# A change to a kernel

A Trainium2 kernel in raw Bass. Each change is traced through the code before it is run; then its result is given, and at the end why.

## The inputs

From the reference program:

~~~python
kernel_name = 'mk_dlrm_tower_d1_rec_r8_466c62'
~~~

The reference program's inputs, by name, type and shape:

~~~text
dense_ctx: float32 [512, 16]
ids: int32 [512, 32]
tbl_0: float32 [125000, 64]
tbl_1: float32 [125000, 64]
tbl_2: float32 [125000, 64]
tbl_3: float32 [1000, 64]
tbl_4: float32 [12500, 64]
tbl_5: float32 [12500, 64]
tbl_6: float32 [1250, 64]
tbl_7: float32 [12500, 64]
tbl_8: float32 [1250, 64]
tbl_9: float32 [1000, 64]
tbl_10: float32 [1000, 64]
tbl_11: float32 [1000, 64]
tbl_12: float32 [12500, 64]
tbl_13: float32 [1250, 64]
tbl_14: float32 [1250, 64]
tbl_15: float32 [1250, 64]
tbl_16: float32 [1000, 64]
tbl_17: float32 [12500, 64]
tbl_18: float32 [12500, 64]
tbl_19: float32 [12500, 64]
tbl_20: float32 [1250, 64]
tbl_21: float32 [1250, 64]
tbl_22: float32 [1250, 64]
tbl_23: float32 [1250, 64]
tbl_24: float32 [1000, 64]
tbl_25: float32 [1250, 64]
tbl_26: float32 [1250, 64]
tbl_27: float32 [1000, 64]
tbl_28: float32 [1000, 64]
tbl_29: float32 [1250, 64]
tbl_30: float32 [1250, 64]
tbl_31: float32 [1250, 64]
W_top1: float32 [208, 512]
b_top1: float32 [512]
W_top2: float32 [512, 256]
b_top2: float32 [256]
W_top3: float32 [256, 1]
L0_rec_w0: float32 [128, 1024]
L0_rec_b0: float32 [128]
L0_rec_w1: float32 [128, 2048]
L0_rec_b1: float32 [128]
~~~

## The kernel

This version passes the check below.

~~~python
from contextlib import ExitStack
import concourse.bass as bass
from concourse import mybir
import numpy as np
F32 = mybir.dt.float32
F32R = mybir.dt.float32r
I32 = mybir.dt.int32
ALU = mybir.AluOpType
ACT = mybir.ActivationFunctionType
AX_X = mybir.AxisListType.X
P = 128
B, F, D = 512, 32, 64
H = 64
NC = B // P
NS = 8
N = NS * D
G = B // NS
GC = P // NS
T = 4
LAST = G - 1
REPEATS = 5
LAYER_2 = "ACBD"
HALF = dict(A=0, C=0, B=1, D=1)
SWAP = dict(A=0, C=1, B=0, D=1)
ZF, ZS = 5, 3
def mode(unit):
    name, g = unit
    if name in "PD":
        return "F"
    if g == LAST and name != "A":
        return "F" if name == "B" else "V"
    if name == "A" and g < 11 and g % 2:
        return "F"
    if name == "C" and g < 11:
        return "P" if g % 2 else "V"
    if name == "C" and g < 43:
        return "V" if g % 3 == 0 else "P"
    return "P"
FIRST_BATCHES = [(0, 0, 12), (0, 12, 12), (0, 24, 6), (0, 30, 2)]
PER_PERIOD = [[3] * 10 + [2], [2] * 16, [2] * 16]
LATER_BATCHES = [(c, sum(PER_PERIOD[c - 1][:i]), n) for c in range(1, NC) for i, n in enumerate(PER_PERIOD[c - 1])]
BATCHES = FIRST_BATCHES + LATER_BATCHES
BATCH_SEMS = 4
STORES = [sum(min(m, REPEATS) for b, _, m in BATCHES if b == c) for c in range(NC)]
def gathered_count(n):
    return 16 * sum(BATCHES[i][2] for i in range(n % BATCH_SEMS, n + 1, BATCH_SEMS))
def batch_of(g):
    return len(FIRST_BATCHES) + g if g < len(LATER_BATCHES) else None
def period(g):
    if g < 0:
        return [("P", 0)]
    return [u for u in [("A", g), ("P", g + 1), ("C", g), ("B", g), ("D", g)] if u[1] < G]
UNITS = [u for g in range(-1, G) for u in period(g)]
WHOLE = [u for u in UNITS if mode(u) == "F"]
SPLIT = [u for u in UNITS if mode(u) != "F"]
LOW = {m: [u for u in SPLIT if mode(u) == m] for m in "PV"}
NTH = {u: i + 1 for i, u in enumerate(UNITS)}
NTH_WHOLE = {u: i + 1 for i, u in enumerate(WHOLE)}
NTH_SPLIT = {u: i + 1 for i, u in enumerate(SPLIT)}
NTH_LOW = {u: i + 1 for m in "PV" for i, u in enumerate(LOW[m])}
WHOLE_NAMES = "PABD"
SPLIT_NAMES = "ACB"
def slot(u):
    return (NTH[u] - 1) % ZF
def split_slot(u):
    return (NTH_SPLIT[u] - 1) % ZS
def closing(g):
    if mode(("B", g)) != "F":
        return ("B", g)
    return ("C", g) if mode(("C", g)) != "F" else ("D", g)
def view(t, offset, dims):
    whole = t[:]
    return bass.AP(tensor=whole.tensor, offset=offset, ap=[list(whole.ap[0])] + [list(d) for d in dims])
def dlrm_tower(nc, dense_ctx, ids, tables, W_top1, b_top1, W_top2, b_top2, W_top3, w0, b0, w1, b1,
               eye, out):
    with ExitStack() as ctx:
        def sb(name, shape, dt=F32):
            return ctx.enter_context(nc.sbuf_tensor(name, shape, dt))
        def ps(name, shape):
            return ctx.enter_context(nc.psum_tensor(name, shape, F32))
        def sem(name):
            return ctx.enter_context(nc.semaphore(name))
        emb = sb("emb", [P, 2, F, D])
        idx = sb("idx", [P, NC, F], I32)
        wh = sb("wh", [P, len(SPLIT_NAMES), T, P], F32R)
        wl = sb("wl", [P, len(SPLIT_NAMES), T, P], F32R)
        wf = sb("wf", [P, len(WHOLE_NAMES), T, P])
        wSf = sb("wSf", [P, P])
        wS = sb("wS", [P, P], F32R)
        ident = sb("ident", [P, P])
        bias0 = sb("bias0", [P, 1])
        bias1 = sb("bias1", [P, 1])
        xs = sb("xs", [P, 3 * T + 2, N])
        zf = sb("zf", [P, ZF, T, N])
        zh = sb("zh", [P, ZS, T, N], F32R)
        zl = sb("zl", [P, ZS, T, N], F32R)
        zS = sb("zS", [P, N], F32R)
        zd = sb("zd", [P, B])
        zsum2 = sb("zsum2", [P, B])
        wt1a = sb("wt1a", [P, B])
        wt1b = sb("wt1b", [P, B])
        wt2 = sb("wt2", [P, 4, 256])
        wt3 = sb("wt3", [P, 2])
        bt1 = sb("bt1", [P, 4])
        bt2 = sb("bt2", [P, 2])
        dense = sb("dense", [P, NC, 16])
        xd = [xs[:, 0:T], xs[:, T:2 * T]]
        xe = xs[:, 2 * T:3 * T]
        x0 = xs[:, 3 * T]
        xt = xs[:, 3 * T + 1]
        xs_flat = xs[:].rearrange("p t n -> p (t n)")
        w0_twice = xs_flat[:, 0:2048]
        w0_ext = xs_flat[:, 2048:4096]
        w1_nat = xs_flat[:, 4096:6144]
        zf_flat = zf[:].rearrange("p a t n -> p (a t n)")
        w1_ext = zf_flat[:, 0:4096]
        sym = zf_flat[:, 4096:4096 + 512]
        sym16 = zf_flat[:, 4608:4608 + 128]
        w1_rot = zf_flat[:, 5120:5120 + 2048]
        emb_flat = emb[:].rearrange("p c f d -> p (c f d)")
        act1 = emb_flat[:, 0:2048].rearrange("p (m n) -> p m n", m=4)
        act2 = emb_flat[:, 2048:3072].rearrange("p (m n) -> p m n", m=2)
        yrow = emb_flat[0:1, 3072:3584]
        py1 = ps("py1", [P, 2, N])
        py2 = ps("py2", [P, 2, N])
        hid = ps("hid", [P, 2, N])
        px0 = ps("px0", [P, N])
        pzS = ps("pzS", [P, N])
        banks = [py1[:, 0], py2[:, 0], py2[:, 1], hid[:, 0], hid[:, 1]]
        top1 = [hid[:, 0], hid[:, 1], px0[:], py1[:, 0]]
        top2 = [pzS[:], py1[:, 1]]
        x_dram = nc.dram_tensor("x_dram", [NC, REPEATS * F, P * D], F32, kind="Internal")
        ids_in, consts_in, cin_in, top_in = sem("ids_in"), sem("consts_in"), sem("cin_in"), sem("top_in")
        gathered = [sem("gathered%d" % i) for i in range(BATCH_SEMS)]
        x_stored = [sem("x_stored%d" % c) for c in range(NC)]
        cleared, w_doubled, w_turned = sem("cleared"), sem("w_doubled"), sem("w_turned")
        w_high, w_low, s_low, dense_turned = sem("w_high"), sem("w_low"), sem("s_low"), sem("dense_turned")
        x0_in, xt_in, xe_in = sem("x0_in"), sem("xt_in"), sem("xe_in")
        xd_in = [sem("xd_in0"), sem("xd_in1")]
        x0_ready = sem("x0_ready")
        mult, hi, used_whole, used_split = sem("mult"), sem("hi"), sem("used_whole"), sem("used_split")
        lo = dict(V=sem("lo_v"), P=sem("lo_p"))
        s_mult, s_hi, s_lo = sem("s_mult"), sem("s_hi"), sem("s_lo")
        y1_ready, straight, swapped = sem("y1_ready"), sem("straight"), sem("swapped")
        dir1_ready, dir2_ready = sem("dir1_ready"), sem("dir2_ready")
        sum1_done, sum2_done = sem("sum1_done"), sem("sum2_done")
        top_mm, top_act = sem("top_mm"), sem("top_act")
        y_ready, y_out = sem("y_ready"), sem("y_out")
        def need_low(eng, u):
            eng.wait_ge(lo[mode(u)], NTH_LOW[u])
        def need_used(eng, u):
            if mode(u) == "F":
                eng.wait_ge(used_whole, NTH_WHOLE[u])
            else:
                eng.wait_ge(used_split, NTH_SPLIT[u])
        block = ctx.enter_context(nc.Block())
        @block.sync
        def _(sp):
            sp.dma_start(idx[:], ids.rearrange("(c p) f -> p c f", p=P)).then_inc(ids_in, 16)
            sp.dma_start(ident[:], eye).then_inc(consts_in, 16)
            sp.dma_start(w0_twice[:, 0:1024], w0).then_inc(cin_in, 16)
            sp.dma_start(w0_twice[:, 1024:2048], w0).then_inc(cin_in, 16)
            sp.dma_start(w1_nat, w1).then_inc(cin_in, 16)
            sp.dma_start(bias0[:], b0.rearrange("(p a) -> p a", a=1)).then_inc(consts_in, 16)
            sp.dma_start(bias1[:], b1.rearrange("(p a) -> p a", a=1)).then_inc(consts_in, 16)
            sp.dma_start(wt1a[H:P, :], W_top1[0:H, :]).then_inc(top_in, 16)
            sp.dma_start(wt1b[:], W_top1[H:H + P, :]).then_inc(top_in, 16)
            sp.dma_start(wt2[:], W_top2.rearrange("(k p) n -> p k n", p=P)).then_inc(top_in, 16)
            sp.dma_start(wt3[:], W_top3.rearrange("(k p) n -> p (k n)", p=P), allow_slow_non_contiguous=True).then_inc(top_in, 16)
            sp.dma_start(bt1[:], b_top1.rearrange("(k p) -> p k", p=P), allow_slow_non_contiguous=True).then_inc(top_in, 16)
            sp.dma_start(bt2[:], b_top2.rearrange("(k p) -> p k", p=P), allow_slow_non_contiguous=True).then_inc(top_in, 16)
            sp.dma_start(dense[:], dense_ctx.rearrange("(c p) n -> p c n", p=P)).then_inc(top_in, 16)
            sp.wait_ge(cleared, 2)
            sp.dma_start(wt1a[0:16, :], W_top1[H + P:H + P + 16, :]).then_inc(top_in, 16)
            def store_batch(n):
                c, f, m = BATCHES[n]
                sp.wait_ge(gathered[n % BATCH_SEMS], gathered_count(n))
                if m < REPEATS:
                    for i in range(m):
                        dst = x_dram[c, f + i:f + i + 1, :]
                        sp.dma_start(bass.AP(tensor=dst.tensor, offset=dst.offset, ap=[[D, P], [F * P * D, REPEATS], [1, D]]),
                                     view(emb, (c % 2 * F + f + i) * D, [[0, REPEATS], [1, D]])).then_inc(x_stored[c], 16)
                else:
                    for i in range(REPEATS):
                        dst = x_dram[c, i * F + f:i * F + f + 1, :]
                        sp.dma_start(bass.AP(tensor=dst.tensor, offset=dst.offset, ap=[[D, P], [P * D, m], [1, D]]),
                                     emb[:, c % 2, f:f + m, :]).then_inc(x_stored[c], 16)
            def rows(k, r):
                return x_dram[k // GC, r:r + 1, N * (k % GC):N * (k % GC) + N]
            def run_of_rows(k, r):
                src = rows(k, r)
                return bass.AP(tensor=src.tensor, offset=src.offset, ap=[[P * D, P], [1, N]])
            def block_rows(k, j, t):
                src = rows(k, 4 * t + j)
                return bass.AP(tensor=src.tensor, offset=src.offset, ap=[[P * D, F], [4 * P * D, T], [1, N]])
            def load_x0(k):
                if k % GC == 0:
                    sp.wait_ge(x_stored[k // GC], 16 * STORES[k // GC])
                if k >= 1:
                    sp.wait_ge(x0_ready, k)
                sp.dma_start(x0, run_of_rows(k, 0)).then_inc(x0_in, 16)
            def load_xt(k):
                if k >= 1:
                    sp.wait_ge(s_mult, k)
                sp.dma_start(xt, run_of_rows(k, 16)).then_inc(xt_in, 16)
            def load_xd(k):
                if k >= 2:
                    sp.wait_ge(mult, NTH["C", k - 2])
                for j in (0, 2, 1, 3):
                    sp.dma_start(xd[k % 2][F * j:F * j + F], block_rows(k, j, 0)).then_inc(xd_in[k % 2], 16)
            def load_xe(k):
                if k >= 1:
                    sp.wait_ge(mult, NTH["D", k - 1])
                for j in (0, 2, 1, 3):
                    sp.dma_start(xe[F * j:F * j + F], block_rows(k, j, T)).then_inc(xe_in, 16)
            for n in range(len(FIRST_BATCHES)):
                store_batch(n)
            sp.wait_ge(w_turned, 6)
            load_x0(0)
            load_xd(0)
            load_xt(0)
            load_xd(1)
            load_x0(1)
            load_xt(1)
            load_xe(0)
            for g in range(G):
                if g + 2 < G:
                    load_x0(g + 2)
                    load_xt(g + 2)
                    load_xd(g + 2)
                if g >= 1 and batch_of(g - 1) is not None:
                    store_batch(batch_of(g - 1))
                if g + 1 < G:
                    load_xe(g + 1)
            sp.wait_ge(y_ready, 1)
            sp.dma_start(out.rearrange("b a -> a b"), yrow).then_inc(y_out, 16)
            sp.wait_ge(y_out, 16)
        @block.gpsimd
        def _(pool):
            pool.wait_ge(ids_in, 16)
            def gather(n, i):
                c, first, m = BATCHES[n]
                if i >= m:
                    return
                f = first + i
                if i == 0 and c >= 2:
                    pool.wait_ge(x_stored[c - 2], 16 * STORES[c - 2])
                if i == 0 and n >= BATCH_SEMS:
                    pool.wait_ge(gathered[n % BATCH_SEMS], gathered_count(n - BATCH_SEMS))
                pool.indirect_dma_start(
                    out=emb[:, c % 2, f, :], out_offset=None, in_=tables[f],
                    in_offset=bass.IndirectOffsetOnAxis(ap=idx[:, c, f:f + 1], axis=0),
                ).then_inc(gathered[n % BATCH_SEMS], 16)
            def low(u):
                if mode(u) != "P":
                    return
                s, q = slot(u), split_slot(u)
                pool.wait_ge(hi, NTH_SPLIT[u])
                pool.tensor_tensor(zl[:, q], zf[:, s], zh[:, q].bitcast(F32), ALU.subtract).then_inc(lo["P"], 1)
            for n, (_, _, m) in enumerate(FIRST_BATCHES):
                for i in range(m):
                    gather(n, i)
            for g in range(G):
                n = batch_of(g)
                low(("A", g))
                if n is not None:
                    gather(n, 0)
                low(("C", g))
                if n is not None:
                    gather(n, 1)
                low(("B", g))
                if n is not None:
                    gather(n, 2)
        @block.scalar
        def _(act):
            for b, name in enumerate("PACBD"):
                act.wait_ge(w_turned, b + 1)
                if name in WHOLE_NAMES:
                    act.activation(wf[:, WHOLE_NAMES.index(name)].rearrange("p t n -> p (t n)"), banks[b], ACT.Copy).then_inc(w_high, 1)
                if name in SPLIT_NAMES:
                    act.activation(wh[:, SPLIT_NAMES.index(name)].rearrange("p t n -> p (t n)"), banks[b], ACT.Copy).then_inc(w_high, 1)
            act.wait_ge(w_turned, 6)
            act.activation(wS[:], pzS[:, 0:P], ACT.Copy).then_inc(w_high, 1)
            act.activation(wSf[:], pzS[:, 0:P], ACT.Copy).then_inc(w_high, 1)
            act.wait_ge(consts_in, 48)
            def copy_x0(k):
                act.wait_ge(x0_in, 16 * (k + 1))
                if k == 0:
                    act.wait_ge(s_low, 3)
                else:
                    act.wait_ge(s_mult, k)
                act.activation(px0[:], x0, ACT.Copy).then_inc(x0_ready, 1)
            def high(u):
                if mode(u) == "F":
                    return
                s, q, i = slot(u), split_slot(u), NTH_SPLIT[u]
                act.wait_ge(mult, NTH[u])
                if i > ZS:
                    act.wait_ge(used_split, i - ZS)
                act.activation(zh[:, q], zf[:, s], ACT.Copy).then_inc(hi, 1)
            def high_s(k):
                act.wait_ge(s_mult, k + 1)
                if k >= 1:
                    act.wait_ge(y1_ready, k)
                act.activation(zS[:], pzS[:], ACT.Copy).then_inc(s_hi, 1)
            def finish_straight(k):
                act.wait_ge(y1_ready, k + 1)
                if k >= 1:
                    act.wait_ge(mult, NTH["B", k - 1])
                else:
                    act.wait_ge(w_low, 3)
                act.activation(hid[0:H, 0], py1[0:H, k % 2], ACT.Relu, bias=bias0[0:H]).then_inc(straight, 1)
                act.activation(hid[H:P, 0], py1[0:H, k % 2], ACT.Relu, bias=bias0[0:H]).then_inc(straight, 1)
            def finish_dir1(k):
                act.activation(py1[H:P, k % 2], py1[H:P, k % 2], ACT.Relu, bias=bias0[H:P]).then_inc(dir1_ready, 1)
            def finish_swapped(k):
                if k >= 1:
                    act.wait_ge(mult, NTH["D", k - 1])
                act.activation(hid[0:F, 1], py1[F:H, k % 2], ACT.Relu, bias=bias0[F:H]).then_inc(swapped, 1)
                act.activation(hid[F:H, 1], py1[0:F, k % 2], ACT.Relu, bias=bias0[0:F]).then_inc(swapped, 1)
                act.wait_ge(swapped, 3 * k + 2)
                act.activation(hid[H:P, 1], hid[0:H, 1], ACT.Copy).then_inc(swapped, 1)
            def finish_2(g):
                need_used(act, closing(g))
                act.activation(py2[:, g % 2], py2[:, g % 2], ACT.Relu, bias=bias1[:]).then_inc(dir2_ready, 1)
            copy_x0(0)
            high_s(0)
            copy_x0(1)
            finish_straight(0)
            finish_dir1(0)
            finish_swapped(0)
            for g in range(G):
                high(("A", g))
                if g + 1 < G:
                    high_s(g + 1)
                    if g + 2 < G:
                        copy_x0(g + 2)
                high(("C", g))
                if g >= 1:
                    finish_2(g - 1)
                high(("B", g))
                if g + 1 < G:
                    finish_straight(g + 1)
                    finish_dir1(g + 1)
                    finish_swapped(g + 1)
            finish_2(LAST)
            for m in range(4):
                act.wait_ge(top_mm, m + 1)
                act.activation(act1[:, m], top1[m], ACT.Relu, bias=bt1[:, m:m + 1]).then_inc(top_act, 1)
            for m in range(2):
                act.wait_ge(top_mm, 4 + m + 1)
                act.activation(act2[:, m], top2[m], ACT.Relu, bias=bt2[:, m:m + 1]).then_inc(top_act, 1)
            act.wait_ge(top_mm, 7)
            act.activation(yrow, py2[0:1, 0], ACT.Copy).then_inc(y_ready, 1)
        @block.vector
        def _(dve):
            dve.memset(wt1a[0:H], 0.0).then_inc(cleared, 1)
            dve.memset(zd[0:H], 0.0).then_inc(cleared, 1)
            dve.wait_ge(cin_in, 48)
            dve.tensor_copy(w0_ext.rearrange("p (h a f) -> p h a f", a=2, f=F),
                            w0_twice[:, 0:1024].rearrange("p (h a f) -> p h a f", a=1, f=F)
                            .to_broadcast([P, F, 2, F])).then_inc(w_doubled, 1)
            dve.tensor_copy(w1_ext.rearrange("p (h a f) -> p h a f", a=2, f=F),
                            w1_nat.rearrange("p (h a f) -> p h a f", a=1, f=F)
                            .to_broadcast([P, H, 2, F])).then_inc(w_doubled, 1)
            dve.wait_ge(w_doubled, 2)
            straight_w = view(xs, 2048, [[1, 16], [2 * F + 1, F]])
            crossed_w = view(xs, 0, [[F, 16], [F + 1, F]])
            dve.tensor_tensor(sym.rearrange("p (r i) -> p r i", i=F), straight_w, crossed_w, ALU.add).then_inc(w_doubled, 1)
            dve.wait_ge(w_doubled, 3)
            dve.tensor_copy(sym[:, 0:F], view(xs, 2048, [[2 * F + 1, F]])).then_inc(w_doubled, 1)
            dve.tensor_copy(sym16.rearrange("p (j i) -> p j i", i=F),
                            view(xs, 2048 + 16, [[0, 4], [2 * F + 1, F]])).then_inc(w_doubled, 1)
            for half in range(2):
                for swap in range(2):
                    for u in range(2):
                        group = w1_rot[:, 512 * (2 * half + swap):512 * (2 * half + swap) + 512]
                        dve.tensor_copy(group.rearrange("p (s u i) -> p s u i", u=2, i=F)[:, :, u],
                                        view(zf, F * (u ^ swap) * 2 * F + 16 * half + u, [[2, 8], [2 * F + 1, F]])
                                        ).then_inc(w_doubled, 1)
            done = 0
            for b, name in enumerate("PACBD"):
                done += (name in WHOLE_NAMES) + (name in SPLIT_NAMES)
                if name in SPLIT_NAMES:
                    q = SPLIT_NAMES.index(name)
                    dve.wait_ge(w_high, done)
                    dve.tensor_tensor(wl[:, q].rearrange("p t n -> p (t n)"), banks[b],
                                      wh[:, q].rearrange("p t n -> p (t n)").bitcast(F32), ALU.subtract).then_inc(w_low, 1)
            dve.wait_ge(w_high, done + 2)
            dve.tensor_tensor(wS[32:64], wSf[32:64], wS[32:64].bitcast(F32), ALU.subtract).then_inc(s_low, 1)
            dve.tensor_tensor(wS[96:128], wSf[96:128], wS[96:128].bitcast(F32), ALU.subtract).then_inc(s_low, 1)
            dve.wait_ge(dense_turned, 1)
            dve.wait_ge(cleared, 2)
            dve.tensor_copy(zd[0:16], px0[0:16]).then_inc(s_low, 1)
            dve.wait_ge(w_turned, 6)
            def products(u):
                name, g = u
                if NTH[u] > ZF:
                    prev = UNITS[NTH[u] - 1 - ZF]
                    if mode(prev) == "F":
                        need_used(dve, prev)
                    else:
                        need_low(dve, prev)
                if name == "P":
                    dve.wait_ge(xd_in[g % 2], 16 * T * (g // 2 + 1))
                    dve.wait_ge(x0_ready, g + 1)
                    left, right = xd[g % 2], view(px0, 0, [[0, T], [1, N]])
                else:
                    if name == "A":
                        dve.wait_ge(straight, 2 * (g + 1))
                    if name == "C":
                        dve.wait_ge(swapped, 3 * (g + 1))
                    if name == "B":
                        dve.wait_ge(xe_in, 16 * T * (g + 1))
                    left, right = (xe if HALF[name] else xd[g % 2]), view(hid, N * SWAP[name], [[0, T], [1, N]])
                dve.tensor_tensor(zf[:, slot(u)], left, right, ALU.mult).then_inc(mult, 1)
            def products_s(k):
                dve.wait_ge(xt_in, 16 * (k + 1))
                if k >= 1:
                    dve.wait_ge(s_lo, k)
                dve.tensor_tensor(pzS[:], xt, px0[:], ALU.mult).then_inc(s_mult, 1)
            def low_s(k):
                dve.wait_ge(s_hi, k + 1)
                dve.tensor_tensor(zS[H:P], pzS[H:P], zS[H:P].bitcast(F32), ALU.subtract).then_inc(s_lo, 1)
            def low(u):
                if mode(u) != "V":
                    return
                s, q = slot(u), split_slot(u)
                dve.wait_ge(hi, NTH_SPLIT[u])
                dve.tensor_tensor(zl[:, q], zf[:, s], zh[:, q].bitcast(F32), ALU.subtract).then_inc(lo["V"], 1)
            def sum_1(k):
                dve.wait_ge(dir1_ready, k + 1)
                dve.tensor_reduce(zd[H:P, NS * k:NS * k + NS], py1[H:P, k % 2].rearrange("p (b d) -> p b d", d=D),
                                  AX_X, ALU.add).then_inc(sum1_done, 1)
            def sum_2(g):
                dve.wait_ge(dir2_ready, g + 1)
                dve.tensor_reduce(zsum2[:, NS * g:NS * g + NS], py2[:, g % 2].rearrange("p (b d) -> p b d", d=D),
                                  AX_X, ALU.add).then_inc(sum2_done, 1)
            products(("P", 0))
            products_s(0)
            low_s(0)
            for g in range(G):
                products(("A", g))
                if g + 1 < G:
                    products(("P", g + 1))
                    products_s(g + 1)
                sum_1(g)
                products(("C", g))
                if g + 1 < G:
                    low_s(g + 1)
                products(("B", g))
                if g >= 1:
                    sum_2(g - 1)
                low(("C", g))
                products(("D", g))
            sum_2(LAST)
        @block.tensor
        def _(pe):
            pe.wait_ge(consts_in, 48)
            pe.wait_ge(w_doubled, 5 + 8)
            for t in range(T * 5):
                src = sym[:, P * t:P * t + P] if t < T else w1_rot[:, P * (t - T):P * (t - T) + P]
                tr = pe.transpose(banks[t // T][:, P * (t % T):P * (t % T) + P], src, ident[:])
                if t % T == T - 1:
                    tr.then_inc(w_turned, 1)
            pe.transpose(pzS[:, 0:P], sym16, ident[:]).then_inc(w_turned, 1)
            pe.wait_ge(top_in, 16 * 8)
            for c in range(NC):
                tr = pe.transpose(px0[0:16, P * c:P * c + P], dense[:, c, :], ident[:])
            tr.then_inc(dense_turned, 1)
            def bank(u):
                return (py1 if u[0] == "P" else py2)[:, u[1] % 2]
            def main(u):
                name, g = u
                s, y, first = slot(u), bank(u), name in "PA"
                if name == "P" and g >= 2:
                    pe.wait_ge(swapped, 3 * (g - 1))
                    pe.wait_ge(sum1_done, g - 1)
                if name == "A" and g >= 2:
                    pe.wait_ge(sum2_done, g - 1)
                if mode(u) == "F":
                    ends = name != "P" and closing(g) == u
                    w = WHOLE_NAMES.index(name)
                    pe.wait_ge(mult, NTH[u])
                    for h in range(T):
                        mm = pe.matmul(y, wf[:, w, h], zf[:, s, h], start=first and h == 0, stop=ends and h == T - 1)
                    mm.then_inc(used_whole, 1)
                else:
                    q, w = split_slot(u), SPLIT_NAMES.index(name)
                    pe.wait_ge(hi, NTH_SPLIT[u])
                    for h in range(T):
                        pe.matmul(y, wh[:, w, h], zh[:, q, h], start=first and h == 0, stop=False)
                        pe.matmul(y, wl[:, w, h], zh[:, q, h], start=False, stop=False)
            def late(u):
                name, g = u
                if mode(u) == "F":
                    return
                q, w, y, ends = split_slot(u), SPLIT_NAMES.index(name), bank(u), closing(g) == u
                need_low(pe, u)
                for h in range(T):
                    mm = pe.matmul(y, wh[:, w, h], zl[:, q, h], start=False, stop=ends and h == T - 1)
                mm.then_inc(used_split, 1)
            def tail(k):
                pe.wait_ge(s_lo, k + 1)
                pe.matmul(py1[:, k % 2], wS[:], zS[:], start=False, stop=True).then_inc(y1_ready, 1)
            def top_1_begin(m):
                cols = slice(P * m, P * m + P)
                pe.matmul(top1[m], wt1a[:, cols], zd[:], start=True, stop=False)
            def top_1_end(m):
                pe.matmul(top1[m], wt1b[:, P * m:P * m + P], zsum2[:], start=False, stop=True).then_inc(top_mm, 1)
            pe.wait_ge(s_low, 3)
            pe.wait_ge(w_low, 3)
            main(("P", 0))
            tail(0)
            for g in range(G):
                main(("A", g))
                if g >= 1:
                    late(("B", g - 1))
                if g + 1 < G:
                    main(("P", g + 1))
                    tail(g + 1)
                late(("A", g))
                main(("C", g))
                main(("B", g))
                main(("D", g))
                late(("C", g))
            late(("B", LAST))
            pe.wait_ge(mult, len(UNITS))
            pe.wait_ge(sum1_done, G)
            for m in range(4):
                top_1_begin(m)
            pe.wait_ge(sum2_done, G)
            for m in range(4):
                top_1_end(m)
            for m in range(2):
                for k in range(4):
                    if m == 0:
                        pe.wait_ge(top_act, k + 1)
                    mm = pe.matmul(top2[m], wt2[:, k, P * m:P * m + P], act1[:, k], start=k == 0, stop=k == 3)
                mm.then_inc(top_mm, 1)
            for k in range(2):
                pe.wait_ge(top_act, 4 + k + 1)
                mm = pe.matmul(py2[0:1, 0], wt3[:, k:k + 1], act2[:, k], start=k == 0, stop=k == 1)
            mm.then_inc(top_mm, 1)
_SMALL = ["W_top1", "b_top1", "W_top2", "b_top2", "W_top3", "L0_rec_w0", "L0_rec_b0", "L0_rec_w1", "L0_rec_b1"]
_INS = ["dense_ctx", "ids"] + ["tbl_%d" % f for f in range(F)] + _SMALL
def kernel(**inputs):
    import concourse.bacc as _bacc
    from concourse.bass_utils import run_bass_kernel_spmd as _run
    nc = _bacc.Bacc("TRN2", target_bir_lowering=False, num_devices=1)
    arrays, args = {}, {}
    given = {name: np.ascontiguousarray(inputs[name]) for name in _INS}
    given["eye"] = np.eye(P, dtype=np.float32)
    for name, a in given.items():
        arrays["in_" + name] = a
        args[name] = nc.dram_tensor("in_" + name, a.shape, mybir.dt.from_np(a.dtype), kind="ExternalInput").ap()
    out = nc.dram_tensor("out_0", (B, 1), F32, kind="ExternalOutput").ap()
    dlrm_tower(nc, args["dense_ctx"], args["ids"], [args["tbl_%d" % f] for f in range(F)],
               *[args[name] for name in _SMALL], args["eye"], out)
    r = _run(nc, [arrays], core_ids=[0])
    return r.results[0]["out_0"]
~~~

## The check

Each version is built for the chip and then run in the instruction-level simulator with its race detector on. The run must end, and the outputs must be finite and agree with the reference within bounds. A version can fail by a data race, a semaphore race, a deadlock, NaN or inf, wrong values, a read of memory that it has not written, or a refusal by the build. The simulator fills memory that was never written with NaN and refuses most reads of bytes that still belong to an earlier tile.

## Change 1, to the kernel above

~~~diff
--- before.py
+++ after.py
@@ -18,14 +18,14 @@
 GC = P // NS
 T = 4
 LAST = G - 1
-REPEATS = 5
+REPEATS = 2
 LAYER_2 = "ACBD"
 HALF = dict(A=0, C=0, B=1, D=1)
 SWAP = dict(A=0, C=1, B=0, D=1)
 ZF, ZS = 5, 3
 def mode(unit):
     name, g = unit
-    if name in "PD":
+    if name in "PD" or unit == ("A", 0):
         return "F"
     if g == LAST and name != "A":
         return "F" if name == "B" else "V"
@@ -68,9 +68,9 @@
     if mode(("B", g)) != "F":
         return ("B", g)
     return ("C", g) if mode(("C", g)) != "F" else ("D", g)
-def view(t, offset, dims):
+def view(t, offset, dims, partitions=P):
     whole = t[:]
-    return bass.AP(tensor=whole.tensor, offset=offset, ap=[list(whole.ap[0])] + [list(d) for d in dims])
+    return bass.AP(tensor=whole.tensor, offset=offset, ap=[[whole.ap[0][0], partitions]] + [list(d) for d in dims])
 def dlrm_tower(nc, dense_ctx, ids, tables, W_top1, b_top1, W_top2, b_top2, W_top3, w0, b0, w1, b1,
                eye, out):
     with ExitStack() as ctx:
@@ -95,6 +95,10 @@
         zh = sb("zh", [P, ZS, T, N], F32R)
         zl = sb("zl", [P, ZS, T, N], F32R)
         zS = sb("zS", [P, N], F32R)
+        x32 = sb("x32", [F, N])
+        x0_first = sb("x0_first", [P, N])
+        turns = sb("turns", [F, 2 * F])
+        spreads = sb("spreads", [F, T + 2, P])
         zd = sb("zd", [P, B])
         zsum2 = sb("zsum2", [P, B])
         wt1a = sb("wt1a", [P, B])
@@ -129,15 +133,20 @@
         banks = [py1[:, 0], py2[:, 0], py2[:, 1], hid[:, 0], hid[:, 1]]
         top1 = [hid[:, 0], hid[:, 1], px0[:], py1[:, 0]]
         top2 = [pzS[:], py1[:, 1]]
+        xd_first = [py2[:, 0], py2[:, 1], hid[:, 0], hid[:, 1]]
+        xt_first = py1[:, 1]
         x_dram = nc.dram_tensor("x_dram", [NC, REPEATS * F, P * D], F32, kind="Internal")
-        ids_in, consts_in, cin_in, top_in = sem("ids_in"), sem("consts_in"), sem("cin_in"), sem("top_in")
+        ids_in, consts_in, top_in = sem("ids_in"), sem("consts_in"), sem("top_in")
+        eye_in, w0_in, w1_in = sem("eye_in"), sem("w0_in"), sem("w1_in")
         gathered = [sem("gathered%d" % i) for i in range(BATCH_SEMS)]
         x_stored = [sem("x_stored%d" % c) for c in range(NC)]
-        cleared, w_doubled, w_turned = sem("cleared"), sem("w_doubled"), sem("w_turned")
+        cleared, w0_doubled, w1_doubled, w_turned = sem("cleared"), sem("w0_doubled"), sem("w1_doubled"), sem("w_turned")
         w_high, w_low, s_low, dense_turned = sem("w_high"), sem("w_low"), sem("s_low"), sem("dense_turned")
         x0_in, xt_in, xe_in = sem("x0_in"), sem("xt_in"), sem("xe_in")
         xd_in = [sem("xd_in0"), sem("xd_in1")]
         x0_ready = sem("x0_ready")
+        turns_ready, x32_in, x32_last, x_spread = sem("turns_ready"), sem("x32_in"), sem("x32_last"), sem("x_spread")
+        x0_first_ready, first_tiles = sem("x0_first_ready"), sem("first_tiles")
         mult, hi, used_whole, used_split = sem("mult"), sem("hi"), sem("used_whole"), sem("used_split")
         lo = dict(V=sem("lo_v"), P=sem("lo_p"))
         s_mult, s_hi, s_lo = sem("s_mult"), sem("s_hi"), sem("s_lo")
@@ -157,10 +166,10 @@
         @block.sync
         def _(sp):
             sp.dma_start(idx[:], ids.rearrange("(c p) f -> p c f", p=P)).then_inc(ids_in, 16)
-            sp.dma_start(ident[:], eye).then_inc(consts_in, 16)
-            sp.dma_start(w0_twice[:, 0:1024], w0).then_inc(cin_in, 16)
-            sp.dma_start(w0_twice[:, 1024:2048], w0).then_inc(cin_in, 16)
-            sp.dma_start(w1_nat, w1).then_inc(cin_in, 16)
+            sp.dma_start(ident[:], eye).then_inc(eye_in, 16)
+            sp.dma_start(w0_twice[:, 0:1024], w0).then_inc(w0_in, 16)
+            sp.dma_start(w0_twice[:, 1024:2048], w0).then_inc(w0_in, 16)
+            sp.dma_start(w1_nat, w1).then_inc(w1_in, 16)
             sp.dma_start(bias0[:], b0.rearrange("(p a) -> p a", a=1)).then_inc(consts_in, 16)
             sp.dma_start(bias1[:], b1.rearrange("(p a) -> p a", a=1)).then_inc(consts_in, 16)
             sp.dma_start(wt1a[H:P, :], W_top1[0:H, :]).then_inc(top_in, 16)
@@ -189,20 +198,22 @@
                 return x_dram[k // GC, r:r + 1, N * (k % GC):N * (k % GC) + N]
             def run_of_rows(k, r):
                 src = rows(k, r)
-                return bass.AP(tensor=src.tensor, offset=src.offset, ap=[[P * D, P], [1, N]])
+                return bass.AP(tensor=src.tensor, offset=src.offset, ap=[[P * D, F], [1, N]])
+            def load_x0(k):
+                if k % GC == 0:
+                    sp.wait_ge(x_stored[k // GC], 16 * STORES[k // GC])
+                if k >= 2:
+                    sp.wait_ge(x0_ready, k - 1)
+                for j in range(4):
+                    sp.dma_start(x0[F * j:F * j + F], run_of_rows(k, 0)).then_inc(x0_in, 16)
+            def load_xt(k):
+                if k >= 2:
+                    sp.wait_ge(s_mult, k)
+                for j in range(4):
+                    sp.dma_start(xt[F * j:F * j + F], run_of_rows(k, 16)).then_inc(xt_in, 16)
             def block_rows(k, j, t):
                 src = rows(k, 4 * t + j)
                 return bass.AP(tensor=src.tensor, offset=src.offset, ap=[[P * D, F], [4 * P * D, T], [1, N]])
-            def load_x0(k):
-                if k % GC == 0:
-                    sp.wait_ge(x_stored[k // GC], 16 * STORES[k // GC])
-                if k >= 1:
-                    sp.wait_ge(x0_ready, k)
-                sp.dma_start(x0, run_of_rows(k, 0)).then_inc(x0_in, 16)
-            def load_xt(k):
-                if k >= 1:
-                    sp.wait_ge(s_mult, k)
-                sp.dma_start(xt, run_of_rows(k, 16)).then_inc(xt_in, 16)
             def load_xd(k):
                 if k >= 2:
                     sp.wait_ge(mult, NTH["C", k - 2])
@@ -216,17 +227,19 @@
             for n in range(len(FIRST_BATCHES)):
                 store_batch(n)
             sp.wait_ge(w_turned, 6)
-            load_x0(0)
+            sp.wait_ge(x_stored[0], 16 * STORES[0])
             load_xd(0)
-            load_xt(0)
+            load_x0(1)
             load_xd(1)
-            load_x0(1)
             load_xt(1)
             load_xe(0)
+            load_x0(2)
             for g in range(G):
                 if g + 2 < G:
-                    load_x0(g + 2)
                     load_xt(g + 2)
+                if g + 3 < G:
+                    load_x0(g + 3)
+                if g + 2 < G:
                     load_xd(g + 2)
                 if g >= 1 and batch_of(g - 1) is not None:
                     store_batch(batch_of(g - 1))
@@ -273,6 +286,24 @@
                     gather(n, 2)
         @block.scalar
         def _(act):
+            act.wait_ge(eye_in, 16)
+            act.activation(turns[:].rearrange("p (a f) -> p a f", a=2), view(ident, 0, [[0, 2], [1, F]], F), ACT.Copy).then_inc(turns_ready, 1)
+            act.wait_ge(turns_ready, 1)
+            for n, (first, step) in enumerate([(0, 0)] + [(4 * t, 1) for t in range(T)] + [(16, 0)]):
+                act.activation(spreads[:, n].rearrange("p (j i) -> p j i", i=F), view(turns, first, [[step, 4], [1, F]], F),
+                               ACT.Copy).then_inc(turns_ready, 1)
+            act.wait_ge(w1_in, 16)
+            act.activation(w1_ext.rearrange("p (h a f) -> p h a f", a=2, f=F),
+                           w1_nat.rearrange("p (h a f) -> p h a f", a=1, f=F)
+                           .to_broadcast([P, H, 2, F]), ACT.Copy).then_inc(w1_doubled, 1)
+            act.wait_ge(w1_doubled, 1)
+            for half in range(2):
+                for swap in range(2):
+                    for u in range(2):
+                        group = w1_rot[:, 512 * (2 * half + swap):512 * (2 * half + swap) + 512]
+                        act.activation(group.rearrange("p (s u i) -> p s u i", u=2, i=F)[:, :, u],
+                                       view(zf, F * (u ^ swap) * 2 * F + 16 * half + u, [[2, 8], [2 * F + 1, F]]),
+                                       ACT.Copy).then_inc(w1_doubled, 1)
             for b, name in enumerate("PACBD"):
                 act.wait_ge(w_turned, b + 1)
                 if name in WHOLE_NAMES:
@@ -282,13 +313,20 @@
             act.wait_ge(w_turned, 6)
             act.activation(wS[:], pzS[:, 0:P], ACT.Copy).then_inc(w_high, 1)
             act.activation(wSf[:], pzS[:, 0:P], ACT.Copy).then_inc(w_high, 1)
-            act.wait_ge(consts_in, 48)
+            act.wait_ge(consts_in, 32)
+            def load_x32(n):
+                c, f, m = BATCHES[n]
+                last = n == len(FIRST_BATCHES) - 1
+                act.wait_ge(gathered[n % BATCH_SEMS], gathered_count(n))
+                if m < NS:
+                    for i in range(f, f + m):
+                        act.dma_start(x32[i:i + 1, :], emb[0:NS, c, i, :]).then_inc(x32_last if last else x32_in, 16)
+                else:
+                    for b in range(NS):
+                        act.dma_start(x32[f:f + m, D * b:D * b + D], emb[b:b + 1, c, f:f + m, :]).then_inc(x32_in, 16)
             def copy_x0(k):
-                act.wait_ge(x0_in, 16 * (k + 1))
-                if k == 0:
-                    act.wait_ge(s_low, 3)
-                else:
-                    act.wait_ge(s_mult, k)
+                act.wait_ge(x0_in, 64 * k)
+                act.wait_ge(s_mult, k)
                 act.activation(px0[:], x0, ACT.Copy).then_inc(x0_ready, 1)
             def high(u):
                 if mode(u) == "F":
@@ -323,7 +361,10 @@
             def finish_2(g):
                 need_used(act, closing(g))
                 act.activation(py2[:, g % 2], py2[:, g % 2], ACT.Relu, bias=bias1[:]).then_inc(dir2_ready, 1)
-            copy_x0(0)
+            for n in range(len(FIRST_BATCHES)):
+                load_x32(n)
+            act.wait_ge(x_spread, 1)
+            act.activation(x0_first[:], px0[:], ACT.Copy).then_inc(x0_first_ready, 1)
             high_s(0)
             copy_x0(1)
             finish_straight(0)
@@ -356,28 +397,18 @@
         def _(dve):
             dve.memset(wt1a[0:H], 0.0).then_inc(cleared, 1)
             dve.memset(zd[0:H], 0.0).then_inc(cleared, 1)
-            dve.wait_ge(cin_in, 48)
+            dve.wait_ge(w0_in, 32)
             dve.tensor_copy(w0_ext.rearrange("p (h a f) -> p h a f", a=2, f=F),
                             w0_twice[:, 0:1024].rearrange("p (h a f) -> p h a f", a=1, f=F)
-                            .to_broadcast([P, F, 2, F])).then_inc(w_doubled, 1)
-            dve.tensor_copy(w1_ext.rearrange("p (h a f) -> p h a f", a=2, f=F),
-                            w1_nat.rearrange("p (h a f) -> p h a f", a=1, f=F)
-                            .to_broadcast([P, H, 2, F])).then_inc(w_doubled, 1)
-            dve.wait_ge(w_doubled, 2)
+                            .to_broadcast([P, F, 2, F])).then_inc(w0_doubled, 1)
+            dve.wait_ge(w0_doubled, 1)
             straight_w = view(xs, 2048, [[1, 16], [2 * F + 1, F]])
             crossed_w = view(xs, 0, [[F, 16], [F + 1, F]])
-            dve.tensor_tensor(sym.rearrange("p (r i) -> p r i", i=F), straight_w, crossed_w, ALU.add).then_inc(w_doubled, 1)
-            dve.wait_ge(w_doubled, 3)
-            dve.tensor_copy(sym[:, 0:F], view(xs, 2048, [[2 * F + 1, F]])).then_inc(w_doubled, 1)
+            dve.tensor_tensor(sym.rearrange("p (r i) -> p r i", i=F), straight_w, crossed_w, ALU.add).then_inc(w0_doubled, 1)
+            dve.wait_ge(w0_doubled, 2)
+            dve.tensor_copy(sym[:, 0:F], view(xs, 2048, [[2 * F + 1, F]])).then_inc(w0_doubled, 1)
             dve.tensor_copy(sym16.rearrange("p (j i) -> p j i", i=F),
-                            view(xs, 2048 + 16, [[0, 4], [2 * F + 1, F]])).then_inc(w_doubled, 1)
-            for half in range(2):
-                for swap in range(2):
-                    for u in range(2):
-                        group = w1_rot[:, 512 * (2 * half + swap):512 * (2 * half + swap) + 512]
-                        dve.tensor_copy(group.rearrange("p (s u i) -> p s u i", u=2, i=F)[:, :, u],
-                                        view(zf, F * (u ^ swap) * 2 * F + 16 * half + u, [[2, 8], [2 * F + 1, F]])
-                                        ).then_inc(w_doubled, 1)
+                            view(xs, 2048 + 16, [[0, 4], [2 * F + 1, F]])).then_inc(w0_doubled, 1)
             done = 0
             for b, name in enumerate("PACBD"):
                 done += (name in WHOLE_NAMES) + (name in SPLIT_NAMES)
@@ -401,12 +432,21 @@
                         need_used(dve, prev)
                     else:
                         need_low(dve, prev)
+                if u == ("P", 0):
+                    dve.wait_ge(x0_first_ready, 1)
+                    for t in range(T):
+                        dve.wait_ge(x_spread, t + 2)
+                        part = dve.tensor_tensor(zf[:, slot(u), t], xd_first[t], x0_first[:], ALU.mult)
+                        part.then_inc(mult if t == T - 1 else first_tiles, 1)
+                    return
                 if name == "P":
                     dve.wait_ge(xd_in[g % 2], 16 * T * (g // 2 + 1))
-                    dve.wait_ge(x0_ready, g + 1)
+                    dve.wait_ge(x0_ready, g)
                     left, right = xd[g % 2], view(px0, 0, [[0, T], [1, N]])
                 else:
                     if name == "A":
+                        if g == 0:
+                            dve.wait_ge(xd_in[0], 16 * T)
                         dve.wait_ge(straight, 2 * (g + 1))
                     if name == "C":
                         dve.wait_ge(swapped, 3 * (g + 1))
@@ -415,10 +455,13 @@
                     left, right = (xe if HALF[name] else xd[g % 2]), view(hid, N * SWAP[name], [[0, T], [1, N]])
                 dve.tensor_tensor(zf[:, slot(u)], left, right, ALU.mult).then_inc(mult, 1)
             def products_s(k):
-                dve.wait_ge(xt_in, 16 * (k + 1))
                 if k >= 1:
+                    dve.wait_ge(xt_in, 64 * k)
                     dve.wait_ge(s_lo, k)
-                dve.tensor_tensor(pzS[:], xt, px0[:], ALU.mult).then_inc(s_mult, 1)
+                else:
+                    dve.wait_ge(x_spread, T + 2)
+                left, right = (xt, px0[:]) if k >= 1 else (xt_first, x0_first[:])
+                dve.tensor_tensor(pzS[:], left, right, ALU.mult).then_inc(s_mult, 1)
             def low_s(k):
                 dve.wait_ge(s_hi, k + 1)
                 dve.tensor_tensor(zS[H:P], pzS[H:P], zS[H:P].bitcast(F32), ALU.subtract).then_inc(s_lo, 1)
@@ -441,10 +484,10 @@
             low_s(0)
             for g in range(G):
                 products(("A", g))
+                sum_1(g)
                 if g + 1 < G:
                     products(("P", g + 1))
                     products_s(g + 1)
-                sum_1(g)
                 products(("C", g))
                 if g + 1 < G:
                     low_s(g + 1)
@@ -456,9 +499,11 @@
             sum_2(LAST)
         @block.tensor
         def _(pe):
-            pe.wait_ge(consts_in, 48)
-            pe.wait_ge(w_doubled, 5 + 8)
+            pe.wait_ge(eye_in, 16)
+            pe.wait_ge(w0_doubled, 4)
             for t in range(T * 5):
+                if t >= T and t % T == 0:
+                    pe.wait_ge(w1_doubled, 1 + 2 * (t // T))
                 src = sym[:, P * t:P * t + P] if t < T else w1_rot[:, P * (t - T):P * (t - T) + P]
                 tr = pe.transpose(banks[t // T][:, P * (t % T):P * (t % T) + P], src, ident[:])
                 if t % T == T - 1:
@@ -481,8 +526,13 @@
                 if mode(u) == "F":
                     ends = name != "P" and closing(g) == u
                     w = WHOLE_NAMES.index(name)
-                    pe.wait_ge(mult, NTH[u])
+                    if u != ("P", 0):
+                        pe.wait_ge(mult, NTH[u])
                     for h in range(T):
+                        if u == ("P", 0) and h < T - 1:
+                            pe.wait_ge(first_tiles, h + 1)
+                        elif u == ("P", 0):
+                            pe.wait_ge(mult, 1)
                         mm = pe.matmul(y, wf[:, w, h], zf[:, s, h], start=first and h == 0, stop=ends and h == T - 1)
                     mm.then_inc(used_whole, 1)
                 else:
@@ -510,8 +560,18 @@
                 pe.matmul(top1[m], wt1b[:, P * m:P * m + P], zsum2[:], start=False, stop=True).then_inc(top_mm, 1)
             pe.wait_ge(s_low, 3)
             pe.wait_ge(w_low, 3)
+            def warm_up(n, bank):
+                for i in range(n):
+                    pe.matmul(bank, wf[:, 0, i % T], wf[:, 1].rearrange("p t n -> p (t n)"), start=True, stop=True)
+            pe.wait_ge(turns_ready, 1 + T + 2)
+            pe.wait_ge(x32_in, 16 * 22)
+            warm_up(2, py1[:, 0])
+            pe.wait_ge(x32_last, 16 * 2)
+            for n, y in enumerate([px0[:]] + xd_first + [xt_first]):
+                pe.matmul(y, spreads[:, n], x32[:], start=True, stop=True).then_inc(x_spread, 1)
             main(("P", 0))
             tail(0)
+            warm_up(3, py1[:, 1])
             for g in range(G):
                 main(("A", g))
                 if g >= 1:
~~~

### Trace

1. The diff, in order.
   - `REPEATS` goes 5→2 (`x_dram`, `STORES`, `store_batch`). `("A", 0)` becomes mode F. `view` gains a partition count.
   - New SBUF: `x32`, `x0_first`, `turns`, `spreads`. PSUM aliases: `xd_first` (py2 0/1, hid 0/1) and `xt_first` (py1 1).
   - Semaphores are split: `eye_in`, `w0_in`, `w1_in`, `w0_doubled`, `w1_doubled`. New ones: `turns_ready`, `x32_in`, `x32_last`, `x_spread`, `x0_first_ready`, `first_tiles`.
   - SP: x0 and xt come by four DMAs each, from k=1, and the loads are reordered.
   - ACT: builds `turns`/`spreads`, takes over `w1_ext`/`w1_rot`, issues the x32 DMAs, fills `x0_first`.
   - DVE: group 0 uses PSUM inputs, and `sum_1` moves before P(g+1).
   - PE: new waits, spreading matmuls, `warm_up`.

2. Do two copies in `x_dram` reach every row read? It has 64 rows. x0 reads rows 0..31 four times and xt reads 16..47. `block_rows` at most starts at row 19, plus 31, plus 12, which is row 62. Batches all have m ≥ 2, so each takes the `else` branch with 2 DMAs. Chunk 0 gives `STORES` 8, and later batches also count min(m,2)=2. The counts agree.

3. Chunk boundaries: `load_x0(16)` runs at g=13, after the eleventh store of chunk 1 at g=11. `load_x0(32)` runs at g=29, with the last chunk 2 store at g=27. `load_x0(48)` runs at g=45, with the last store at g=43. SP never waits on a store it has yet to issue.

4. Constants. `turns[p, a*32+f]` is the identity twice. `spreads[:,1+t]` reads columns 4t+j+i, at most 12+3+31=46 < 64, so the matmul gives row (4t+j+i) mod 32 at partition 32j+i, the same as `block_rows`. n=0 gives i and n=5 gives 16+i (mod 32). ACT waits on `turns_ready` 1 before reading back. Increments total 1+6=7, which PE awaits. The operands have K=32, M=128, N=512, one bank each.

5. Is `w1_rot` ready per bank? `w1_doubled` is 1 after `w1_ext`, then two per group. PE waits 3, 5, 7, 9 at t=4, 8, 12, 16, matching 1+8=9. ACT writes zf_flat 0:4096 and 5120:7168; DVE's sym and sym16 sit in 4096:4736, disjoint. `w0_doubled` reaches 4 and is awaited. `w0_in` is 32. `consts_in` now counts only the two biases, 32. PE gets the identity through `eye_in`.

6. x32. The first two batches take 8 DMAs each and the third 6, so 22, and PE waits 16*22. The last takes 2, so `x32_last` 32. Full totals are awaited, so mixed completions do no harm. Columns D*b come from partition b, matching `rows(0, f)`. Source [1,12,64] against destination [12,64], and [8,64] against [1,512], differ in shape but have equal elements. Whether the builder insists on equal shapes is not printed; the runs of 64 elements are consistent.

7. Can a gather overwrite emb half 0 while ACT's DMAs read it? Chunk 2 gathers start at g=11, after Pool's `low(("A", 2))` waited on `hi`. That follows `mult`, then `x_spread`, then PE's waits on both x32 semaphores, so it is ordered. ACT's wait on `gathered` counts cannot be met by a later batch, because Pool itself waits for the earlier count first.

8. Are the banks free when spread into? PE waited `w_low` 3 and `s_low` 3. DVE waited `w_high` 9 before the wS work, covering ACT's reads of all weight banks including hid 1. The third `s_low` covers the read of px0 by the zd copy. `xt_first` in py1 1 has no earlier user. `warm_up(2, py1[:, 0])` reads wf, written under those same counts, and precedes P0's `start=True` on PE.

9. Group 0 on DVE: tile t waits `x_spread` t+2, which is `xd_first[t]`, and multiplies by `x0_first` in SBUF, so there is one PSUM input. PE waits `first_tiles` 1, 2, 3 and `mult` 1. `products_s(0)` waits 6. Does the second warm-up overwrite `xt_first` under its reader? `tail(0)` first waits `s_lo` 1, after `s_mult` 1 by way of `s_hi`, so that read is done. P1 then starts py1 1 afresh. ACT's later writes of hid follow `y1_ready` 1, hence `mult` 1, after the last hid read.

10. x0 handshake. `copy_x0(1)` waits 64 and `s_mult` 1, and gives `x0_ready` 1. P1 needs 1. `load_x0(2)` needs 1, `load_x0(3)` needs 2, given by `copy_x0(2)` after `s_mult` 2. Middle, k=20: the load waits 19, the copy waits 1280 and `s_mult` 20. Last, k=63: the load is issued at g=60 on `x0_ready` 62. xt: load k≥2 waits `s_mult` k, whose k-th increment is `products_s(k-1)`; the reader waits 64k. No next load can fill an earlier count. A0 now waits `xd_in[0]` 64 itself, since P0 no longer does.

11. A0 in mode F. Whole order is P0, A0, P1, D0, the order of PE's `main` calls. Split order is C0, B0, C1, B1, matching `late`: C0 ends g=0, B0 comes in g=1. D0 (6th) awaits P0 in slot 0. A1 (7th) awaits `used_whole` 2. C1 awaits `lo_v` 1, issued before D0. `late(("A", 0))` and both `low` calls return. Nothing circular appears.

12. `sum_1(g)` before P(g+1): `dir1_ready` g+1 comes from `finish_dir1(g)`, right after `finish_straight(g)`, which needs `tail(g)` and B(g-1) only. P(g+1) is not needed, so no cycle.

13. Space: about 172,400 bytes before, plus x32 2048, x0_first 2048, turns 256, spreads 3072, near 179,800 bytes, below the roughly 208 KiB the Trainium skill gives as usable (SBUF page). PSUM still has 8 banks.

14. Forecast: no fault found. The riskiest new access is the second warm-up onto py1 1, closed by `pe.wait_ge(s_lo, k + 1)` in `tail(0)`. The remaining doubt is the shape difference in the x32 DMAs. A pass is expected.

Verdict before the run: it passes the check (chance of passing: 86 in 100).

### Result

The version passed the check. It also gave the right result on a Trainium2 chip.

## Why change 1 passed

A near version failed with a semaphore race:

~~~text
SemaphoreRace: Activation (I-2281) waits for semaphore $101 consts_in >= 16, which can be met by SP (I-53) (incremented it to 16) and also by SP (I-58) (incremented it to 48): on hardware the wait may pass after either.
~~~

From that version to this one:

~~~diff
--- before.py
+++ after.py
@@ -138,5 +138,5 @@
         x_dram = nc.dram_tensor("x_dram", [NC, REPEATS * F, P * D], F32, kind="Internal")
         ids_in, consts_in, top_in = sem("ids_in"), sem("consts_in"), sem("top_in")
-        w0_in, w1_in = sem("w0_in"), sem("w1_in")
+        eye_in, w0_in, w1_in = sem("eye_in"), sem("w0_in"), sem("w1_in")
         gathered = [sem("gathered%d" % i) for i in range(BATCH_SEMS)]
         x_stored = [sem("x_stored%d" % c) for c in range(NC)]
@@ -146,5 +146,5 @@
         xd_in = [sem("xd_in0"), sem("xd_in1")]
         x0_ready = sem("x0_ready")
-        turns_ready, x32_in, x_spread = sem("turns_ready"), sem("x32_in"), sem("x_spread")
+        turns_ready, x32_in, x32_last, x_spread = sem("turns_ready"), sem("x32_in"), sem("x32_last"), sem("x_spread")
         x0_first_ready, first_tiles = sem("x0_first_ready"), sem("first_tiles")
         mult, hi, used_whole, used_split = sem("mult"), sem("hi"), sem("used_whole"), sem("used_split")
@@ -167,5 +167,5 @@
         def _(sp):
             sp.dma_start(idx[:], ids.rearrange("(c p) f -> p c f", p=P)).then_inc(ids_in, 16)
-            sp.dma_start(ident[:], eye).then_inc(consts_in, 16)
+            sp.dma_start(ident[:], eye).then_inc(eye_in, 16)
             sp.dma_start(w0_twice[:, 0:1024], w0).then_inc(w0_in, 16)
             sp.dma_start(w0_twice[:, 1024:2048], w0).then_inc(w0_in, 16)
@@ -287,5 +287,5 @@
         @block.scalar
         def _(act):
-            act.wait_ge(consts_in, 16)
+            act.wait_ge(eye_in, 16)
             act.activation(turns[:].rearrange("p (a f) -> p a f", a=2), view(ident, 0, [[0, 2], [1, F]], F), ACT.Copy).then_inc(turns_ready, 1)
             act.wait_ge(turns_ready, 1)
@@ -314,11 +314,12 @@
             act.activation(wS[:], pzS[:, 0:P], ACT.Copy).then_inc(w_high, 1)
             act.activation(wSf[:], pzS[:, 0:P], ACT.Copy).then_inc(w_high, 1)
-            act.wait_ge(consts_in, 48)
+            act.wait_ge(consts_in, 32)
             def load_x32(n):
                 c, f, m = BATCHES[n]
+                last = n == len(FIRST_BATCHES) - 1
                 act.wait_ge(gathered[n % BATCH_SEMS], gathered_count(n))
                 if m < NS:
                     for i in range(f, f + m):
-                        act.dma_start(x32[i:i + 1, :], emb[0:NS, c, i, :]).then_inc(x32_in, 16)
+                        act.dma_start(x32[i:i + 1, :], emb[0:NS, c, i, :]).then_inc(x32_last if last else x32_in, 16)
                 else:
                     for b in range(NS):
@@ -499,5 +500,5 @@
         @block.tensor
         def _(pe):
-            pe.wait_ge(consts_in, 48)
+            pe.wait_ge(eye_in, 16)
             pe.wait_ge(w0_doubled, 4)
             for t in range(T * 5):
@@ -566,5 +567,5 @@
             pe.wait_ge(x32_in, 16 * 22)
             warm_up(2, py1[:, 0])
-            pe.wait_ge(x32_in, 16 * 24)
+            pe.wait_ge(x32_last, 16 * 2)
             for n, y in enumerate([px0[:]] + xd_first + [xt_first]):
                 pe.matmul(y, spreads[:, n], x32[:], start=True, stop=True).then_inc(x_spread, 1)
~~~

The easiest place to break is a wait for one early DMA on a semaphore that later DMAs also raise. ACT now needs the identity first, to build `turns`. In the near version `sp.dma_start(ident[:], eye).then_inc(consts_in, 16)` shared `consts_in` with the two bias loads, and ACT began with `act.wait_ge(consts_in, 16)`. The message says I-53 took it to 16 and I-58 to 48. I-53 is likely the identity load and I-58 likely the second bias load. The bias increments could therefore satisfy the wait while `ident` was incomplete.

The passing lines are `.then_inc(eye_in, 16)` and `act.wait_ge(eye_in, 16)`: one DMA and its full count. `consts_in` keeps two loads, awaited as 32. PE waits on `eye_in` too.

The same split was made for x32. The near version waited for `16 * 22` and then `16 * 24` on one semaphore. Now 22 DMAs raise `x32_in` and two raise `x32_last`, each awaited at its total. The message does not name that pair.

The deciding rule comes from the message: a wait must not be satisfiable by an increment that it does not count and that is ordered neither after the wait nor after the increments it counts. The Trainium skill's DMA page explains why: DMA completion is not FIFO per issuing engine, and DMAs in flight on one semaphore can fill each other's count.

The trace in hindsight. Steps 5 and 6 decided it: `eye_in` is separate, `consts_in` totals 32, and the x32 counts 22 and 2 are full totals. Step 14 ranked the `py1` warm-up as riskiest instead; `tail(0)` does order it.

Step 11, "both `low` calls return": for A0 there is one `low` call, Pool's; DVE calls only `low(("C", g))`.

Step 12, "needs `tail(g)` and B(g-1) only": ACT's queue also puts `copy_x0(g+1)` (for g+1 < G) and, for g ≥ 2, `finish_2(g-2)` before it. None needs P(g+1), so the finding stands.

The space sum recounts to 172,328 + 7,424 = 179,752 bytes. Step 6 left builder acceptance of the unequal x32 shapes open; the pass settles it.

To carry over. When a change makes an engine wait early for one DMA of a group that shares a semaphore, check that no later DMA in flight can satisfy that count: each increment that such a wait does not count should be ordered after the wait or after the increments it counts.
